# A change to a kernel

A Trainium2 kernel in raw Bass. Each change is traced through the code before it is run; then its result is given, and at the end why.

## The inputs

From the reference program:

~~~python
kernel_name = 'mk_macaron_d1_jaxref_r4_9f8d67'
~~~

The reference program's inputs, by name, type and shape:

~~~text
L0_attn_x: float32 [1, 4096, 256]
L0_attn_Wq: float32 [256, 256]
L0_attn_bq: float32 [256]
L0_attn_Wk: float32 [256, 256]
L0_attn_bk: float32 [256]
L0_attn_Wv: float32 [256, 256]
L0_attn_bv: float32 [256]
L0_attn_Wo: float32 [256, 256]
L0_attn_bo: float32 [256]
L0_ffn_router_weight: float32 [256, 8]
L0_ffn_gate_up_proj: float32 [8, 256, 512]
L0_ffn_gate_up_proj_bias: float32 [8, 512]
L0_ffn_down_proj: float32 [8, 256, 256]
L0_ffn_down_proj_bias: float32 [8, 256]
~~~

## The kernel

This version passes the check below. Parts that the changes do not touch are left out, as marked.

~~~python
from contextlib import ExitStack
import concourse.bass as bass
from concourse import mybir
ALU = mybir.AluOpType
ACT = mybir.ActivationFunctionType
AX = mybir.AxisListType
F32 = mybir.dt.float32
F32R = mybir.dt.float32r
BF16 = mybir.dt.bfloat16
I32 = mybir.dt.int32
U32 = mybir.dt.uint32
P = 128
T, H = 4096, 256
NT = T // P
NG = NT // 2
KC = H // P
E, I = 8, 256
F = 2 * I
TOPK = 2
HEADS, HD = 16, 16
ROT = 5
NQ = TOPK * NT
NS = T * TOPK // P + E
NP = NS // 2
FULL = T * TOPK // P + E - 1
RING = 4
QC = 8
QK = QC // 2
NQC = NQ // QC
PAD = 2
ROUND = 12582912.0
LIMIT, ALPHA = 7.0, 1.702
EPS = 1e-5
# ... lines 34 to 41 stand in the diff
C_SIN = C_COS + NT
C_P = C_SIN + NT * ROT
C_EPS = C_P + 2
C_E = C_EPS + 1
NCONST = C_E + E
NB = H
Q32, Q64 = 32, 64
WORK = 8192
def halves(s):
    return min(2, FULL - 2 * s) if isinstance(s, int) else 2
def turned(s):
    return s + 2
def evicted(s, u):
    return s + 1 if isinstance(s, int) and s < NP - 3 else NP - 3 + 2 * (s - NP + 3) + u + 1
def wait(eng, sem, n):
    if not (isinstance(n, int) and n <= 0):
        eng.wait_ge(sem, n)
def repeat(eng, count, body):
    body(0)
    with eng.Fori(1, count) as it:
        body(it)
def stages(eng, step):
    for g in range(4):
        step(g, g, 0)
    with eng.Fori(1, NG // 4 - 1) as it:
        for j in range(4):
            step(it * 4 + j, j, it)
    for g in range(NG - 4, NG):
        step(g, g % 4, g // 4)
class Steps:
# ... lines 72 to 93 left out
        self.n = base + (NG // 4 - 2) * per
        for g in range(NG - 4, NG):
            step(g, g % 4, g // 4)
    def loop(self, count, per, body):
        base = self.n
        body(0)
        with self.eng.Fori(1, count) as it:
            self.n, self.done_in_body = base + it * per, 0
            body(it)
            assert self.done_in_body == per, self.done_in_body
        self.n = base + count * per
def build(nc, x, Wq, bq, Wk, bk, Wv, bv, Wo, bo, Wr, Wup, bup, Wdn, bdn, consts, out):
    ctx = ExitStack()
    def sb(name, shape, dt):
        return ctx.enter_context(nc.sbuf_tensor(name, shape, dt))
    def sem(name):
        return ctx.enter_context(nc.semaphore(name))
    def scratch(name, shape, dt=F32):
        return nc.dram_tensor(name, shape, dt).ap()
    with ctx:
        xn_dram = [scratch(f"xn_dram{n}", [T, H]) for n in range(2)]
        y_dram = [scratch(f"y_dram{n}", [T * TOPK, H]) for n in range(2)]
        q_dram = scratch("q_dram", [P, NT, H])
        xs = sb("xs", [P, NT, H], F32)
        up_w = [sb(f"up_{h}", [P, KC, E, F], F32R) for h in ("hi", "lo")]
        dn_w = [sb(f"dn_{h}", [P, KC, E, H], F32R) for h in ("hi", "lo")]
        qk_w = [sb(f"qk_{h}", [P, KC, 2 * H], F32R) for h in ("hi", "lo")]
        wr = sb("wr", [P, KC, P - E + P], F32)
        biases = sb("biases", [P, NB], BF16)
        select = sb("select", [P, E + 1, P], BF16)
# ... lines 124 to 129 stand in the diff
        cst = sb("cst", [P, NCONST], F32)
# ... lines 131 to 137 stand in the diff
        parity = sb("parity", [P, NS], U32)
        slot_gate = sb("slot_gate", [P, RING, 2], F32)
        gidx = sb("gidx", [P, NS], U32)
        sidx = sb("sidx", [P, NS], U32)
        expert = sb("expert", [1, NS], I32)
        name_col = sb("name_col", [P, E], F32)
        small = sb("small", [P, 48], F32)
        bst = sb("bst", [P, 2, 2, 6], F32)
        sbmv = sb("sbmv", [P, 8], F32)
        work = sb("work", [P, WORK], F32)
        ps = ctx.enter_context(nc.psum_tensor("ps", [P, 8, 512], F32))
        ident = cst[:, C_ID:C_ID + P]
        def area(at, *shape, dt=F32):
            n = 1
            for d in shape:
                n *= d
            words = n // 2 if dt is BF16 else n
            assert at + words <= WORK
            v = work[:, at:at + words]
            if dt is not F32:
                v = v.bitcast(dt)
            names = "abcd"[:len(shape)]
            if len(shape) == 1:
                return v
            return v.rearrange(f"p ({' '.join(names)}) -> p {' '.join(names)}",
                               **dict(zip(names[1:], shape[1:])))
        iotaS = area(2048, P, 2, dt=BF16)
        iotaJ = area(7744, NS, 2, dt=BF16)
        span_mv = area(2560, 4, 8, 2)
        span_sd, span_inv, span_shift = [area(at, 4, 8) for at in (2624, 2656, 2944)]
        span_bst = area(2976, 8, 6)
# ... lines 169 to 175 stand in the diff
        xg = area(0, RING, 2, H + 1)
        glu = area(2056, 2, 2, I)
        upv = area(3080, 2, I)
        act_v = area(3592, 2, 2, I)
        ysb = area(4616, RING, 2, H)
        aTb = [[t[:, :, :, :] for t in pair] for pair in (aT, aT2)]
        ybuf = area(0, 4, 2, TOPK, H)
        xn_a = area(2048, 4, 2, H)
        qk = area(4096, 2, 2, 2 * H)
        rotr = area(6144, 2, 2 * HEADS, ROT)
        roti = area(6464, 2, 2 * HEADS, ROT)
        wv = area(6784, KC, H)
        wo = area(7296, KC, H)
        gT = area(516, KC, H)
        sT = area(1284, KC, P)
        first_hot, second_hot = [area(at, NT, E, dt=BF16) for at in (2560, 2688)]
        hots = area(2560, 2, NT, E, dt=BF16)
        ahead = area(2816, 2 * (PAD + NT) + 1, E, dt=BF16)
# ... lines 194 to 199 stand in the diff
        iint = area(6208, 256, dt=I32)
        bstage = area(2304, NB)
        x_loaded = [sem(f"x_loaded{c}") for c in range(4)]
        consts_loaded = sem("consts_loaded")
        router_loaded = sem("router_loaded")
        out_w_loaded = sem("out_w_loaded")
        raw_loaded = [sem(f"raw_loaded{e}") for e in range(RAW)]
        xn_odd = sem("xn_odd")
        logits_made, logit_T_made, logits_turned_made = sem("logits_made"), sem("logit_T_made"), sem("logits_turned_made")
        raw_hi = sem("raw_hi")
        raw_lo = sem("raw_lo")
        folded = sem("folded")
        up_hi = sem("up_hi")
        qk_loaded, qk_folded, qk_hi, qk_lo = sem("qk_loaded"), sem("qk_folded"), sem("qk_hi"), sem("qk_lo")
        bias_in = sem("bias_in")
        bias_loaded = sem("bias_loaded")
        bias_split = sem("bias_split")
        first_tile_in = sem("first_tile_in")
        consts_made = sem("consts_made")
        iotas_made = sem("iotas_made")
        dve_step = sem("dve_step")
        pool_step = sem("pool_step")
        pool_passed = sem("pool_passed")
        dve_passed = sem("dve_passed")
        class Norm:
            def __init__(self, n):
                s = self.s = lambda name: sem(f"{name}{n}")
                self.var, self.sd, self.norm_in, self.xn = s("var"), s("sd"), s("norm_in"), s("xn")
                self.x_T, self.x_hi, self.x_lo = s("x_T"), s("x_hi"), s("x_lo")
        class Layer(Norm):
# ... lines 230 to 236 stand in the diff
                self.hot_tile, self.hot, self.hot_hi = s("hot_tile"), s("hot"), s("hot_hi")
                self.name_col, self.names_T, self.names = s("name_col"), s("names_T"), s("names")
                self.hot_used, self.routed = s("hot_used"), s("routed")
                self.ones_in = s("ones_in")
                self.gathered = [s(f"gathered_{k}") for k in range(RING)]
                self.scattered = [s(f"scattered_{k}") for k in range(RING)]
                self.gu, self.glu, self.act = s("gu"), s("glu"), s("act")
                self.a_T, self.a_hi, self.a_lo = s("a_T"), s("a_hi"), s("a_lo")
                self.y_ps, self.y_sb = s("y_ps"), s("y_sb")
                self.y_loaded = [s(f"y_loaded_{j}") for j in range(4 if n else 2)]
                self.y_used = s("y_used")
        L = [Layer(0), Layer(1)]
        A = Norm(2)
        qk_ps, qk_sb, rot_parts, rot_done = sem("qk_ps"), sem("qk_sb"), sem("rot_parts"), sem("rot_done")
        rot_cos, g_used = sem("rot_cos"), sem("g_used")
        q_stored = [sem("q_stored_a"), sem("q_stored_b")]
        q_loaded = [sem(f"q_loaded_{j}") for j in range(4)]
        mid_pe, mid_dve, m_hi, m_lo = sem("mid_pe"), sem("mid_dve"), sem("m_hi"), sem("m_lo")
        q_T, q_hi, q_lo, o_ps, x_done = sem("q_T"), sem("q_hi"), sem("q_lo"), sem("o_ps"), sem("x_done")
        out_stored = sem("out_stored")
        block = ctx.enter_context(nc.Block())
        x_v = x.rearrange("b (p i) h -> p (b i) h", p=P)
        out_v = out.rearrange("b (p i) h -> p (b i) h", p=P)
        xn_v = [d.rearrange("(p i) h -> p i h", p=P) for d in xn_dram]
        y_v = [d.rearrange("(p i k) h -> p i k h", p=P, k=TOPK) for d in y_dram]
        def pair(v, g):
            return v[:, bass.ds(g * 2, 2)]
        def y_bank(s):
            return {NP - 3: 0, NP - 1: 1}.get(s, 7) if isinstance(s, int) else 7
        def hot(b):
            h, j, w = ((0, 512, 800), (6208, 6720, 1376))[b]
            return (area(h, QK, P, 2, dt=BF16), area(j, QK, NS, 2, dt=BF16),
                    area(w, 2, QK, NS * 2, dt=BF16).rearrange("p v k (j r) -> p v k j r", r=2))
        @block.sync
        def _(sp):
            sp.dma_start(cst[:, :], consts).then_inc(consts_loaded, 16)
# ... lines 273 to 280 stand in the diff
                up = raws[e % RAW][:, 0:KC * F].rearrange("p (c f) -> p c f", c=KC)
                loaded = raw_loaded[e % RAW]
                sp.dma_start(up[:, 1, :], Wup[e, P:2 * P, :]).then_inc(loaded, 16)
                sp.dma_start(up[SPLIT:P, 0, :], Wup[e, SPLIT:P, :]).then_inc(loaded, 16)
                sp.dma_start(up[1:SPLIT, 0, :], Wup[e, 1:SPLIT, :]).then_inc(loaded, 16)
                sp.dma_start(up[0:1, 0, :], up_bias[e:e + 1, :]).then_inc(loaded, 16)
# ... lines 287 to 300 stand in the diff
                load_folded(qk_raw[:, :, c:c + H], w, w_bias, qk_loaded)
                sp.dma_start(first_row[:, 0, c:c + H], w[0:1, :].to_broadcast([P, H])).then_inc(qk_loaded, 16)
            sp.dma_start(first_row[:, 1, 0:H], Wv[0:1, :].to_broadcast([P, H])).then_inc(qk_loaded, 16)
            def wait_scattered(n):
                for k in range(RING):
                    sp.wait_ge(L[n].scattered[k], 16 * sum(halves(s) for s in range(k, NP, RING)))
            wait_scattered(0)
            for b in range(2):
                sp.dma_start(ybuf[:, b], pair(y_v[0], b)).then_inc(L[0].y_loaded[b], 16)
            sp.wait_ge(qk_lo, 1)
            load_folded(wv, Wv, bv, out_w_loaded)
            sp.dma_start(wo, Wo.rearrange("(c p) o -> p c o", p=P)).then_inc(out_w_loaded, 16)
            with sp.Fori(0, NG // 2 - 1) as it:
                for b in range(2):
                    g = it * 2 + b
                    sp.wait_ge(L[0].y_used, g + 1)
                    sp.dma_start(ybuf[:, b], pair(y_v[0], g + 2)).then_inc(L[0].y_loaded[b], 16)
            for b in range(2):
                sp.wait_ge(q_stored[b], 16 * (NG // 2))
            sp.wait_ge(g_used, NG)
            for j in range(4):
                sp.dma_start(qin[:, j], pair(q_dram, j)).then_inc(q_loaded[j], 16)
            with sp.Fori(0, NG // 4 - 1) as it:
                for j in range(4):
                    g = it * 4 + j
                    sp.wait_ge(q_T, g + 1)
                    sp.dma_start(qin[:, j], pair(q_dram, g + 4)).then_inc(q_loaded[j], 16)
            wait_scattered(1)
            for j in range(4):
                sp.dma_start(ybuf[:, j], pair(y_v[1], j)).then_inc(L[1].y_loaded[j], 16)
            def finish(g, j, more):
                sp.wait_ge(L[1].y_used, g + 1)
                if more:
                    sp.dma_start(ybuf[:, j], pair(y_v[1], g + 4)).then_inc(L[1].y_loaded[j], 16)
                sp.dma_start(pair(out_v, g), pair(xs, g)).then_inc(out_stored, 16)
            with sp.Fori(0, NG // 4 - 1) as it:
                for j in range(4):
                    finish(it * 4 + j, j, True)
            for j in range(4):
                finish(NG - 4 + j, j, False)
            sp.wait_ge(out_stored, 16 * NG)
        @block.gpsimd
        def _(pool):
            st = Steps(pool, pool_step, pool_passed)
            st.done(nc.gpsimd.memset(wr[:, :, :], 0.0))
            pool.dma_start(wr[:, :, P - E:P], Wr.rearrange("(c p) e -> p c e", p=P)).then_inc(router_loaded, 16)
            numbers_v = numbers[:, :].rearrange("p (n k) -> p n k", k=2)
            def make_iotas():
                for k, (dst, n, pattern, base) in enumerate((
                        (iotaS, P, [[1, P], [0, 2]], 0),
                        (iotaJ, NS, [[1, NS], [0, 2]], 0),
                        (numbers_v, NQ // 2, [[2, NQ // 2], [1, 2]], 1))):
                    st.done(nc.gpsimd.iota(iint[:, 0:n * 2], pattern=pattern, base=base, channel_multiplier=0))
                    st.done(nc.gpsimd.tensor_copy(dst[:, :, :], iint[:, 0:n * 2].rearrange("p (a b) -> p a b", b=2)))
            st.mark(nc.gpsimd.memset(bstage, 0.0))
            make_iotas()
            pool.sem_inc(iotas_made, 1)
            def low(dst, src, hi):
                for a in range(KC):
                    for f in range(0, dst.shape[-1], H):
                        ins = nc.gpsimd.tensor_tensor(dst[:, a, f:f + H], src[:, a, f:f + H],
                                                      hi[:, a, f:f + H].bitcast(F32), ALU.subtract)
                return ins
            for e in range(E):
                pool.wait_ge(up_hi, KC * (e + 1))
                low(up_w[1][:, :, e, :], raws[e % RAW][:, 0:KC * F].rearrange("p (c f) -> p c f", c=KC), up_w[0][:, :, e, :])
                pool.wait_ge(raw_hi, e + 1)
                low(dn_w[1][:, :, e, :], raws[e % RAW][:, KC * F:KC * (F + H)].rearrange("p (c f) -> p c f", c=KC),
# ... lines 369 to 376 stand in the diff
                pool.wait_ge(l.routed, 1)
                def gather(s):
                    k = s % RING
                    for u in range(halves(s)):
                        pool.indirect_dma_start(xg[:, k, u, 1:H + 1], None, xn_dram[n],
                                                bass.IndirectOffsetOnAxis(ap=gidx[:, 2 * s + u:2 * s + u + 1], axis=0)
                                                ).then_inc(first_tile_in if s == 0 and u == 0 else l.gathered[k], 16)
                def scatter(s):
                    k = s % RING
                    for u in range(halves(s)):
                        pool.wait_ge(l.y_sb, evicted(s, u))
                        pool.indirect_dma_start(y_dram[n],
                                                bass.IndirectOffsetOnAxis(ap=sidx[:, 2 * s + u:2 * s + u + 1], axis=0),
                                                ysb[:, k, u, :], None, bounds_check=T * TOPK - 1,
                                                oob_is_err=False).then_inc(l.scattered[k], 16)
                for s in range(RING):
                    gather(s)
                for s in range(NP):
                    if s + RING < NP:
                        pool.wait_ge(l.x_lo, turned(s))
                        gather(s + RING)
                    if s >= 2:
                        scatter(s - 2)
                for s in range(NP - 2, NP):
                    scatter(s)
            experts(0)
            pool.wait_ge(qk_hi, 1)
            low(qk_w[1], qk_raw, qk_w[0]).then_inc(qk_lo, 1)
            def first_pass(g, j, it):
                if isinstance(g, int) and g >= NG - 2:
# ... lines 407 to 421 left out
        def _(act):
            def high_up(e, c):
                act.wait_ge(folded, e + 1)
                nc.scalar.activation(up_w[0][:, c, e, :], raws[e % RAW][:, c * F:(c + 1) * F], ACT.Copy).then_inc(up_hi, 1)
            def high_down(e):
                nc.scalar.activation(dn_w[0][:, :, e, :],
                                     raws[e % RAW][:, KC * F:KC * (F + H)].rearrange("p (c f) -> p c f", c=KC),
                                     ACT.Copy).then_inc(raw_hi, 1)
            def high_parts(e):
                for c in range(KC):
                    high_up(e, c)
                high_down(e)
            def sqrt_var(l, b, g):
                act.wait_ge(l.var, g + 1)
                nc.scalar.activation(small[:, 8 + 2 * b:10 + 2 * b],
                                     sbmv[:, 4 * b:4 * b + 4].rearrange("p (u c) -> p u c", c=2)[:, :, 1],
                                     ACT.Sqrt, bias=cst[:, C_EPS:C_EPS + 1]).then_inc(l.sd, 1)
            def normalise(l, dst, g, b, first=0):
                act.wait_ge(l.norm_in, g + 1)
                for u in range(2):
                    ins = nc.scalar.activation(dst[:, u, first:H],
                                               xs[:, bass.ds(g * 2 + u, 1), first:H].rearrange("p a h -> p (a h)"),
                                               ACT.Identity,
                                               bias=small[:, 2 * b + u:1 + 2 * b + u],
                                               scale=small[:, 12 + 2 * b + u:13 + 2 * b + u])
                ins.then_inc(l.xn, 1)
            def span_sqrt(c):
                act.wait_ge(L[0].var, c + 1)
                nc.scalar.activation(span_sd[:, c, :], span_mv[:, c, :, 1], ACT.Sqrt,
                                     bias=cst[:, C_EPS:C_EPS + 1]).then_inc(L[0].sd, 1)
            def span_normalise(g):
# ... lines 453 to 460 stand in the diff
                act.wait_ge(l.xn_T, g + 1)
# ... lines 462 to 468 stand in the diff
            def logits_out(n):
                act.wait_ge(logits_made, n * NG + NG)
                nc.scalar.activation(logit_T, ps[:, 6, 0:2 * P].rearrange("p (u t) -> p u t", u=2),
                                     ACT.Copy).then_inc(logit_T_made, 1)
            def norm_step(l, n, g, b):
                if n == 1 and not (isinstance(g, int) and g == NG - 1):
                    sqrt_var(l, 1 - b, g + 1)
                xn_out(l, n, g, b)
            span_sqrt(0)
            span_normalise(0)
            act.wait_ge(pool_step, 2)
            for q in (0, Q32, Q64):
                act.dma_start(bstage[q:q + E, :], bdn).then_inc(bias_loaded, 16)
                act.dma_start(bstage[q + E:q + E + 1, :], bo.rearrange("(a o) -> a o", a=1)).then_inc(bias_loaded, 16)
            span_normalise(1)
            for g in range(NG):
                if g % 4 == 1 and g + 3 < NG:
                    span_sqrt(g // 4 + 1)
                if g + 2 < NG:
                    span_normalise(g + 2)
                norm_step(L[0], 0, g, g % 2)
# ... lines 490 to 496 stand in the diff
                nc.scalar.activation(first_gate[:, :], small[:, 16:16 + NT], ACT.Sigmoid, scale=-1.0).then_inc(l.gated, 1)
                act.wait_ge(l.gated, 1)
                act.dma_start(xn_v[n][:, :, H - 1:H], first_gate[:, :, None],
                              allow_slow_non_contiguous=True).then_inc(l.gates_stored, 16)
                if n == 0:
                    high_parts(7)
                for ch in range(NQC):
                    act.wait_ge(l.hot_tile, ch + 1)
                    if ch >= 2:
                        act.wait_ge(l.hot_used, ch - 1)
                    _, ht, values = hot(ch % 2)
                    nc.scalar.activation(values[:, 1], ht, ACT.Copy, scale=cst[:, C_P:C_P + 1]).then_inc(l.hot_hi, 1)
                    if ch == 1:
                        act.wait_ge(l.names_T, 1)
                        nc.scalar.activation(expert[:, :], ps[0:1, 5, 0:NS], ACT.Copy).then_inc(l.names, 1)
            def experts(l):
                def x_hi_tile(b, u):
                    act.wait_ge(l.x_T, u + 1)
                    nc.scalar.activation(xT[0][:, b, u],
                                         ps[:, 5 * u, 0:KC * P].rearrange("p (c t) -> p c t", c=KC),
                                         ACT.Copy).then_inc(l.x_hi, 1)
                def x_hi(s, b):
                    act.wait_ge(l.x_T, turned(s))
                    n = halves(s)
                    nc.scalar.activation(xT[0][:, b, 0:n],
                                         ps[:, b, :].rearrange("p (u c t) -> p u c t", u=2, c=KC)[:, 0:n], ACT.Copy).then_inc(l.x_hi, 1)
                def a_hi(s, b):
                    act.wait_ge(l.a_T, s + 1)
                    wait(act, l.y_ps, s - 1)
# ... lines 526 to 528 left out
                def half_glu(s, b, u):
                    if u == 0:
                        wait(act, l.act, s - 1)
# ... lines 532 to 535 left out
                def y_out(s, k, rounds):
                    act.wait_ge(l.y_ps, s + 1)
                    wait(act, l.scattered[k], 32 * rounds)
# ... lines 539 to 590 left out
            def qk_out(g, b, k):
                wait(act, q_stored[b], 16 * k)
                wait(act, g_used, g - 1)
# ... lines 594 to 604 left out
            def store_q(g, b):
                act.wait_ge(rot_done, g + 1)
                act.dma_start(pair(q_dram, g), qk[:, b, :, 0:H]).then_inc(q_stored[b], 16)
            def first_pass(g, j, it):
                b, static = j % 2, isinstance(g, int)
                if not (static and g >= NG):
                    wait(act, g_used, g - 3)
# ... lines 612 to 634 left out
                                 ACT.Copy).then_inc(m_hi, 1)
            q_high(2, 0)
            sqrt_var(L[1], 0, 0)
            def second_pass(g, j, it):
                b = j % 2
                static = isinstance(g, int)
                if not (static and g + 3 >= NG):
                    q_high(g + 3, 1 - b)
                norm_step(L[1], 1, g, b)
            stages(act, second_pass)
            logits_out(1)
            gates(1)
            experts(L[1])
        @block.tensor
        def _(pe):
            def transpose4(bank, src, n=2):
                for u in range(n):
                    for c in range(KC):
                        k = (u * KC + c) * P
                        ins = nc.tensor.transpose(ps[:, bank, k:k + P], src[:, u, c * P:(c + 1) * P], ident)
                return ins
            def bias(out, e):
                nc.tensor.matmul(out, select[:, bass.ds(e, 1), :].rearrange("p a m -> p (a m)"), biases[:, :],
                                 start=True, stop=False)
            def product(out, st_hi, st_lo, mv_hi, mv_lo, stop, start=False):
                nc.tensor.matmul(out, st_hi, mv_hi, start=start, stop=False)
                nc.tensor.matmul(out, st_hi, mv_lo, start=False, stop=False)
                return nc.tensor.matmul(out, st_lo, mv_hi, start=False, stop=stop)
            pe.wait_ge(consts_loaded, 32)
            pe.wait_ge(consts_made, 1)
# ... lines 665 to 671 stand in the diff
                    for c in range(KC):
                        k = (c * 2 + u) * P
                        ins = nc.tensor.transpose(ps[:, g % 2, k:k + P], src[:, u, c * P:(c + 1) * P], ident)
                ins.then_inc(l.xn_T, 1)
            def logits(l, g):
                pe.wait_ge(l.xn_Tsb, g + 1)
                at = P - E - E * g
                for c in range(KC):
                    ins = nc.tensor.matmul(ps[:, 6, 0:2 * P], wr[:, c, at:at + P],
                                           xTf[:, g % 2, c].rearrange("p u t -> p (u t)"),
                                           start=g == 0 and c == 0, stop=g == NG - 1 and c == KC - 1,
                                           skip_group_check=True)
                ins.then_inc(logits_made, 1)
            def logits_turned(n):
                pe.wait_ge(logit_T_made, n + 1)
                by_tile = ps[:, 4, 0:NT * E].rearrange("p (g u e) -> p u g e", u=2, e=E)
                for u in range(2):
                    ins = nc.tensor.transpose(by_tile[:, u], logit_T[:, u, :], ident)
                ins.then_inc(logits_turned_made, 1)
            def layer_norm_loop(l):
                xn_transpose(l, 0)
                for g in range(NG):
                    if g < NG - 1:
                        xn_transpose(l, g + 1)
                    logits(l, g)
                logits_turned(0)
            def route(l):
                pe.wait_ge(l.mask, 1)
                m, four = [t.rearrange("p i e -> p (i e)") for t in (both_hot[:, PAD:, :], four_hot)]
                nc.tensor.matmul(ps[:, 2, 0:(NT + 1) * E], upper[:, :], m, start=True, stop=False)
                for i in range(0, NT, 4):
                    ins = nc.tensor.matmul(ps[:, 2, (i + 1) * E:(NT + 1) * E], ones[:, :], four[:, 0:(NT - i) * E],
                                           start=False, stop=i == NT - 4)
# ... lines 705 to 723 left out
            def experts(l):
# ... lines 725 to 736 left out
                def x_transpose_tile(u):
                    if u == 0:
                        pe.wait_ge(first_tile_in, 16 * (2 if l is L[1] else 1))
# ... lines 740 to 754 left out
                def a_transpose(s, b):
                    pe.wait_ge(l.act, s + 1)
                    wait(pe, l.a_lo, s)
                    transpose4(6, act_v[:, b], halves(s)).then_inc(l.a_T, 1)
                def down(s, b, e):
                    pe.wait_ge(l.a_lo, s + 1)
                    if y_bank(s) == 7:
                        wait(pe, l.y_sb, min(s, NP - 3) if isinstance(s, int) else s)
# ... lines 763 to 817 left out
            def a_in(g, j):
                pe.wait_ge(A.xn, g + 1)
# ... lines 820 to 869 left out
            def attend(g, b):
                for u in range(2):
                    o = ps[:, 4 + b, u * H:(u + 1) * H]
                    if u == 0:
                        wait(pe, x_done, g - 1)
# ... lines 875 to 902 left out
        def _(dve):
# ... lines 904 to 926 left out
            def fold(e):
                dve.wait_ge(raw_loaded[e % RAW], 96 * (e // RAW + 1))
                fold_rows(raws[e % RAW][:, 0:KC * F].rearrange("p (c f) -> p c f", c=KC),
                          first_rows[e % RAW]).then_inc(folded, 1)
# ... lines 931 to 937 left out
            def moments(l, g, b):
                st.hold()
                for u in range(2):
                    ins = v.bn_stats(bst[:, b, u, :], xs[:, bass.ds(g * 2 + u, 1), :].rearrange("p a h -> p (a h)"))
# ... lines 942 to 949 left out
            def normalise(l, dst, g, b, inverted):
                st.need(inverted)
                for u in range(2):
                    ins = v.tensor_scalar(dst[:, u, 0:H], xs[:, bass.ds(g * 2 + u, 1), :].rearrange("p a h -> p (a h)"),
                                          mv[b][u][:, 0:1], small[:, 12 + 2 * b + u:13 + 2 * b + u],
                                          ALU.subtract, ALU.mult)
                ins.then_inc(l.xn, 1)
            def scale_and_shift(l, g, b):
                wait(dve, l.xn, g - 1)
# ... lines 959 to 962 left out
            def select_tiles():
                lo, n = 0, NT
                wide = [P, n, E]
                tiles_in = slice(lo, lo + n)
                lg = ps[:, 4, 0:NT * E].rearrange("p (i e) -> p i e", e=E)
                eiota = cst[:, None, C_E:C_E + E].to_broadcast(wide)
                for k, one_hot in enumerate((first_hot, second_hot)):
                    best, at = top[:, k, tiles_in], pick[:, tiles_in]
                    st.done(v.tensor_reduce(best, lg, AX.X, ALU.max))
                    st.done(v.tensor_tensor(equal, lg, best[:, :, None].to_broadcast(wide), ALU.is_equal))
                    st.done(v.scalar_tensor_tensor(out=candidate, in0=equal, scalar=-float(E), in1=eiota,
                                                   op0=ALU.mult, op1=ALU.add))
                    st.done(v.tensor_reduce(at, candidate, AX.X, ALU.min))
                    st.done(v.tensor_tensor(one_hot[:, tiles_in, :], candidate, at[:, :, None].to_broadcast(wide),
                                            ALU.is_equal))
                    if k == 0:
                        st.done(v.scalar_tensor_tensor(out=logit[:, :, :], in0=one_hot[:, tiles_in, :], scalar=MASKED, in1=lg,
                                                       op0=ALU.mult, op1=ALU.add))
                        lg = logit[:, :, :]
                st.done(v.tensor_tensor(both_hot[:, PAD:PAD + n, :], first_hot[:, tiles_in, :], second_hot[:, tiles_in, :],
                                        ALU.add))
                st.done(v.tensor_tensor(two_hot[:, PAD:, :], both_hot[:, PAD:PAD + n, :], both_hot[:, PAD - 1:PAD + n - 1, :],
                                        ALU.add))
                st.done(v.tensor_tensor(four_hot, two_hot[:, PAD:, :], two_hot[:, PAD - 2:PAD + n - 2, :], ALU.add))
            def span_moments(c):
                dve.wait_ge(x_loaded[c], 16)
                st.hold()
                for t in range(8):
                    ins = v.bn_stats(span_bst[:, t, :], xs[:, 8 * c + t, :])
                st.done(ins)
                st.hold()
                for t in range(8):
                    ins = v.bn_aggr(span_mv[:, c, t, :], span_bst[:, t, :])
                ins.then_inc(L[0].var, 1)
            def span_shifts(c):
                dve.wait_ge(L[0].sd, c + 1)
                st.done(v.reciprocal(span_inv[:, c, :], span_sd[:, c, :]))
                v.scalar_tensor_tensor(out=span_shift[:, c, :], in0=span_mv[:, c, :, 0], scalar=-1.0,
                                       in1=span_inv[:, c, :], op0=ALU.mult, op1=ALU.mult).then_inc(L[0].norm_in, 1)
# ... lines 1002 to 1010 stand in the diff
            span_moments(0)
            span_shifts(0)
            span_normalise(0)
# ... lines 1014 to 1043 stand in the diff
                placed = area(1024, 2, NT, E)
                prod = area(1536, NT, E)
                pos = area(7136, NT, TOPK)
                by_128 = area(7200, NQ)
                posb = area(7328, 2, NQ, dt=BF16)
                tiles = area(7400, 2, 16)
                by_tile_rows = area(7440, E)
                nam = area(7460, 2, NS)
                dve.wait_ge(logits_turned_made, n + 1)
                dve.wait_ge(iotas_made, n + 1)
                st.mark(v.memset(ahead[:, 0:PAD, :], 0.0))
                st.mark(v.memset(ahead[:, PAD + NT:2 * PAD + NT + 1, :], 0.0))
# ... lines 1056 to 1063 stand in the diff
                dve.wait_ge(l.prefix, 1)
                st.done(v.tensor_scalar(by_tile_rows, ps[:, 2, NT * E:(NT + 1) * E], (P - 1) / 2, 1.0 / P, ALU.add,
                                        ALU.mult))
                st.done(v.tensor_scalar(tiles[:, 0, 8:16], by_tile_rows, ROUND, -ROUND, ALU.add, ALU.add))
                c = 0
                for d in (1, 2, 4):
                    st.done(v.tensor_tensor(tiles[:, 1 - c, 8:16], tiles[:, c, 8:16], tiles[:, c, 8 - d:16 - d],
                                            ALU.add))
                    c = 1 - c
                before = tiles[:, c, 7:15]
                st.done(v.scalar_tensor_tensor(out=prod, in0=before[:, None, :].to_broadcast([P, NT, E]), scalar=float(P),
                                               in1=ps[:, 2, 0:NT * E].rearrange("p (i e) -> p i e", e=E),
                                               op0=ALU.mult, op1=ALU.add))
                st.done(v.tensor_tensor(placed, hots, prod[:, None].to_broadcast([P, 2, NT, E]), ALU.mult))
                st.done(v.tensor_reduce(pos.rearrange("p i k -> p k i"), placed, AX.X, ALU.add))
                rows = pos.rearrange("p i k -> p (i k)")
                st.done(v.tensor_scalar(by_128, rows, -(P - 1) / 2, 1.0 / P, ALU.add, ALU.mult))
                st.done(v.tensor_scalar(posb[:, 0, :], by_128, ROUND, -ROUND, ALU.add, ALU.add))
                st.done(v.scalar_tensor_tensor(out=posb[:, 1, :], in0=posb[:, 0, :], scalar=-float(P), in1=rows,
                                               op0=ALU.mult, op1=ALU.add))
                st.done(v.tensor_scalar(name_col[:, 1:E], before[:, 1:E], 2.0, cst[:, C_P:C_P + 1], ALU.mult, ALU.is_le))
                v.tensor_reduce(name_col[:, 0:1], name_col[:, 1:E], AX.X, ALU.add).then_inc(l.name_col, 1)
                for ch in range(NQC):
                    if ch >= 2:
                        dve.wait_ge(l.hot_used, ch - 1)
                    hs, ht, values = hot(ch % 2)
                    def column(src, n):
                        return src[:, ch * QC:(ch + 1) * QC].rearrange("p (k r) -> p k r", r=2)[:, :, None, :].to_broadcast(
                            [P, QK, n, 2])
                    v.tensor_tensor(ht, iotaJ[:, None].to_broadcast([P, QK, NS, 2]), column(posb[:, 0, :], NS),
# ... lines 1094 to 1114 left out
            def experts(l):
# ... lines 1116 to 1137 left out
                def clip(s, b, u):
                    if u == 0:
                        wait(dve, l.act, s)
# ... lines 1141 to 1144 left out
                def activate(s, b, between=None):
                    n = halves(s)
                    ins = clip(s, b, 0)
                    if between is not None:
# ... lines 1149 to 1169 left out
                if l is L[0]:
# ... lines 1171 to 1179 left out
            def combine(l, g, j, k, between=None):
                dve.wait_ge(l.y_loaded[j], 16 * (k + 1))
                def add(c):
                    return v.tensor_tensor(pair(xs, g), pair(xs, g), ybuf[:, j, :, c, :], ALU.add)
                first = st.mark(add(0))
                if between is not None:
# ... lines 1186 to 1194 left out
            def rotate(g, b):
                dve.wait_ge(qk_sb, g + 1)
                wait(dve, rot_done, g)
# ... lines 1198 to 1255 left out
            def add_out(g, b):
                dve.wait_ge(o_ps, g + 1)
                xr = pair(xs, g)
                v.tensor_tensor(xr, xr, ps[:, 4 + b, :].rearrange("p (u h) -> p u h", u=2), ALU.add).then_inc(x_done, 1)
            def second_pass(g, j, it):
# ... lines 1261 to 1265 left out
                wait(dve, l1.xn_stored[b], 16 * k)
                normalise(l1, xn_r[:, b], g, b, inverted)
# ... lines 1268 to 1286 left out
def constants():
# ... lines 1288 to 1296 left out
    c[:, C_COS:C_COS + NT] = np.cos(angles[:, 0]).reshape(P, NT)
    c[:, C_SIN:C_SIN + NT * ROT] = np.sin(angles).reshape(P, NT * ROT)
# ... lines 1299 to 1316 left out
~~~

## The check

Each version is built for the chip and then run in the instruction-level simulator with its race detector on. The run must end, and the outputs must be finite and agree with the reference within bounds. A version can fail by a data race, a semaphore race, a deadlock, NaN or inf, wrong values, a read of memory that it has not written, or a refusal by the build. The simulator fills memory that was never written with NaN and refuses most reads of bytes that still belong to an earlier tile.

## Change 1, to the kernel above

~~~diff
--- before.py
+++ after.py
@@ -34,8 +34,9 @@
 GLU_LIMIT = 6.9999536
 MASKED = -3.0e38
 SKIP = 16384.0
-WEIGHTS_AT = {3: 0, 6: 1, 9: 2, 11: 3, 13: 4, 15: 5}
+WEIGHTS_AT = {3: 0, 5: 1, 7: 2, 9: 3, 11: 4, 13: 5, 15: 6}
 RAW = 3
+ROWS = 5
 SPLIT = 16
 C_ID, C_UP, C_BLK = 0, P, 2 * P
 C_COS = 3 * P
@@ -124,6 +125,7 @@
         first_row = sb("first_row", [P, 2, F], F32)
         up_bias = sb("up_bias", [E, F], F32)
         raw_c = sb("raw_c", [P, 1536], F32)
+        rows_c = sb("rows_c", [P, 2, H], F32)
         xT = [sb(f"xT_{h}", [P, 2, 2, KC, P], F32R) for h in ("hi", "lo")]
         aT = [sb(f"aT_{h}", [P, 2, KC, P], F32R) for h in ("hi", "lo")]
         aT2 = [sb(f"aT2_{h}", [P, 2, KC, P], F32R) for h in ("hi", "lo")]
@@ -131,7 +133,6 @@
         ones = sb("ones", [P, P], BF16)
         numbers = sb("numbers", [P, NQ], BF16)
         upper = sb("upper", [P, P], BF16)
-        logit = sb("logit", [P, NT, E], F32)
         first_gate = sb("first_gate", [P, NT], F32)
         sign = sb("sign", [P, NS], F32)
         second = sb("second", [P, NS], F32)
@@ -169,7 +170,7 @@
         logit_T = area(2688, 2, P)
         first_rows = [first_row[:, b, :] for b in range(2)] + [area(6208, F)]
         raws = [area(3136, 1536), area(4672, 1536), raw_c[:, :]]
-        xn_f = [area(at, 2, H) for at in (0, 512, 6720, 7232)]
+        xn_f = [area(at, 2, H) for at in (0, 512, 6720, 7232)] + [rows_c[:, :, :]]
         qk_raw = area(7168, KC, 2 * H)
         xn_r = area(0, 2, 2, H)
         xTf = area(1024, 2, KC, 2, P)
@@ -194,6 +195,7 @@
         both_hot, two_hot = ahead[:, 0:PAD + NT + 1, :], ahead[:, PAD + NT + 1:, :]
         four_hot = area(1024, NT, E, dt=BF16)
         equal, candidate = [area(at, NT, E) for at in (1536, 1792)]
+        logit = area(7816, NT, E)
         top = area(2176, 2, NT)
         pick = area(2240, NT)
         qin = area(3136, 4, 2, H)
@@ -230,7 +232,7 @@
             def __init__(self, n):
                 super().__init__(n)
                 s = self.s
-                self.xn_stored = [s(f"xn_stored_{j}") for j in range(2 if n else 4)]
+                self.xn_stored = [s(f"xn_stored_{j}") for j in range(2 if n else ROWS)]
                 self.xn_T, self.xn_Tsb = s("xn_T"), s("xn_Tsb")
                 self.mask, self.prefix, self.gap, self.gated = s("mask"), s("prefix"), s("gap"), s("gated")
                 self.gates_stored = s("gates_stored")
@@ -273,8 +275,6 @@
             def load_x(c):
                 sp.dma_start(xs[:, 8 * c:8 * c + 8, :], x_v[:, 8 * c:8 * c + 8, :]).then_inc(x_loaded[c], 16)
             sp.dma_start(up_bias[:, :], bup).then_inc(consts_loaded, 16)
-            for c in range(4):
-                load_x(c)
             def load_raw(e):
                 if e >= RAW:
                     sp.wait_ge(raw_lo, e - RAW + 1)
@@ -287,14 +287,21 @@
                 sp.dma_start(first_rows[e % RAW], Wup[e, 0:1, :].to_broadcast([P, F])).then_inc(loaded, 16)
                 sp.dma_start(raws[e % RAW][:, KC * F:KC * (F + H)].rearrange("p (c f) -> p c f", c=KC),
                              Wdn[e].rearrange("(c p) f -> p c f", p=P)).then_inc(loaded, 16)
+            load_x(0)
+            load_x(1)
             sp.wait_ge(bias_in, 1)
+            load_raw(0)
+            load_x(2)
+            load_raw(1)
+            load_x(3)
             sp.wait_ge(iotas_made, 1)
+            sp.wait_ge(L[0].xn, RAW)
             def load_folded(dst, w, w_bias, loaded):
                 sp.dma_start(dst[:, 1, :], w[P:2 * P, :]).then_inc(loaded, 16)
                 sp.dma_start(dst[SPLIT:P, 0, :], w[SPLIT:P, :]).then_inc(loaded, 16)
                 sp.dma_start(dst[1:SPLIT, 0, :], w[1:SPLIT, :]).then_inc(loaded, 16)
                 sp.dma_start(dst[0:1, 0, :], w_bias.rearrange("(a o) -> a o", a=1)).then_inc(loaded, 16)
-            for e in range(E):
+            for e in range(2, E):
                 load_raw(e)
             sp.wait_ge(L[0].x_T, turned(RING))
             for w, w_bias, c in ((Wq, bq, 0), (Wk, bk, H)):
@@ -369,8 +376,8 @@
                     dn_w[0][:, :, e, :]).then_inc(raw_lo, 1)
             def experts(n):
                 l = L[n]
-                for stored in l.xn_stored:
-                    pool.wait_ge(stored, 16 * (NG // len(l.xn_stored)))
+                for k, stored in enumerate(l.xn_stored):
+                    pool.wait_ge(stored, 16 * len(range(k, NG, len(l.xn_stored))))
                 pool.wait_ge(l.gates_stored, 16)
                 pool.wait_ge(l.hot_used, NQC)
                 nc.gpsimd.memset(xg[:, :, :, 0:1], 1.0).then_inc(l.ones_in, 1)
@@ -453,8 +460,8 @@
                 c = g // 4
                 act.wait_ge(L[0].norm_in, c + 1)
                 t = 2 * (g % 4)
-                wait(act, L[0].xn_stored[g % 4], 16 * (g // 4))
-                nc.scalar.activation(xn_f[g % 4][:, 0, :], xs[:, 2 * g, :], ACT.Identity,
+                wait(act, L[0].xn_stored[g % ROWS], 16 * (g // ROWS))
+                nc.scalar.activation(xn_f[g % ROWS][:, 0, :], xs[:, 2 * g, :], ACT.Identity,
                                      bias=span_shift[:, c, t:t + 1],
                                      scale=span_inv[:, c, t:t + 1]).then_inc(L[0].xn, 1)
             def xn_out(l, n, g, b):
@@ -462,7 +469,7 @@
                 if n == 1:
                     act.dma_start(pair(xn_v[n], g)[:, :, 0:H - 1], xn_r[:, b, :, 1:H]).then_inc(l.xn_stored[b], 16)
                 else:
-                    act.dma_start(pair(xn_v[n], g)[:, :, 0:H - 1], xn_f[g % 4][:, :, 1:H]).then_inc(l.xn_stored[g % 4], 16)
+                    act.dma_start(pair(xn_v[n], g)[:, :, 0:H - 1], xn_f[g % ROWS][:, :, 1:H]).then_inc(l.xn_stored[g % ROWS], 16)
                 wait(act, logits_made, n * NG + g - 1)
                 nc.scalar.activation(xTf[:, b], ps[:, b, :].rearrange("p (c u t) -> p c u t", u=2, c=KC),
                                      ACT.Copy).then_inc(l.xn_Tsb, 1)
@@ -490,7 +497,6 @@
                 if g in WEIGHTS_AT:
                     high_parts(WEIGHTS_AT[g])
             logits_out(0)
-            high_parts(6)
             def gates(n):
                 l = L[n]
                 act.wait_ge(l.gap, 1)
@@ -665,7 +671,7 @@
             pe.wait_ge(router_loaded, 16)
             def xn_transpose(l, g):
                 pe.wait_ge(l.xn, g + 1)
-                src = xn_r[:, g % 2] if l is L[1] else xn_f[g % 4]
+                src = xn_r[:, g % 2] if l is L[1] else xn_f[g % ROWS]
                 for u in range(2):
                     if l is L[0] and u == 1:
                         pe.wait_ge(xn_odd, g + 1)
@@ -1002,9 +1008,9 @@
             def span_normalise(g):
                 c, t = g // 4, 2 * (g % 4) + 1
                 dve.wait_ge(L[0].norm_in, c + 1)
-                wait(dve, L[0].xn_T, g - 3)
-                wait(dve, L[0].xn_stored[g % 4], 16 * (g // 4))
-                v.tensor_scalar(xn_f[g % 4][:, 1, :], xs[:, 2 * g + 1, :], span_inv[:, c, t:t + 1],
+                wait(dve, L[0].xn_T, g - ROWS + 1)
+                wait(dve, L[0].xn_stored[g % ROWS], 16 * (g // ROWS))
+                v.tensor_scalar(xn_f[g % ROWS][:, 1, :], xs[:, 2 * g + 1, :], span_inv[:, c, t:t + 1],
                                 span_shift[:, c, t:t + 1], ALU.mult, ALU.add).then_inc(xn_odd, 1)
             shift_up_bias()
             make_select()
@@ -1014,30 +1020,30 @@
             span_normalise(1)
             span_moments(1)
             span_normalise(2)
+            span_normalise(3)
             span_shifts(1)
-            span_normalise(3)
             fold(0)
             span_normalise(4)
+            span_normalise(5)
             span_moments(2)
-            span_normalise(5)
+            span_normalise(6)
+            span_normalise(7)
             span_shifts(2)
-            span_normalise(6)
             fold(1)
-            span_normalise(7)
+            span_normalise(8)
             span_moments(3)
-            span_normalise(8)
+            span_normalise(9)
+            span_normalise(10)
             span_shifts(3)
-            span_normalise(9)
             fold(2)
-            span_normalise(10)
-            fold(3)
             span_normalise(11)
             span_normalise(12)
+            fold(3)
+            span_normalise(13)
             fold(4)
-            span_normalise(13)
             span_normalise(14)
+            span_normalise(15)
             fold(5)
-            span_normalise(15)
             fold(6)
             def route(n):
                 l = L[n]
@@ -1056,8 +1062,8 @@
                 select_tiles()
                 v.engine_nop().then_inc(l.mask, 1)
                 v.tensor_tensor(small[:, 16:16 + NT], top[:, 1, :], top[:, 0, :], ALU.subtract).then_inc(l.gap, 1)
-                for stored in l.xn_stored:
-                    dve.wait_ge(stored, 16 * (NG // len(l.xn_stored)))
+                for k, stored in enumerate(l.xn_stored):
+                    dve.wait_ge(stored, 16 * len(range(k, NG, len(l.xn_stored))))
                 if n == 0:
                     fold(7)
                 v.memset(tiles[:, :, 0:8], 0.0)
~~~

### Trace

**1. Inventory, hunk by hunk.**
- Constants: `WEIGHTS_AT` becomes `{3: 0, 5: 1, 7: 2, 9: 3, 11: 4, 13: 5, 15: 6}`; `ROWS = 5` is new.
- SBUF: `rows_c` [P, 2, H] F32 is added, and the tensor `logit` is removed.
- `xn_f` gains `rows_c` as a fifth buffer; `logit` becomes `area(7816, NT, E)`.
- Layer 0's `xn_stored` goes from 4 to 5 semaphores.
- SP: the x loads are split and interleaved with `load_raw(0)` and `load_raw(1)`; a wait on `L[0].xn` for `RAW` is added; the later loop starts at e=2.
- Pool: the totals of the waits on `xn_stored` are counted per buffer.
- ACT: `span_normalise` and `xn_out` index by `ROWS`; `high_parts(6)` after `logits_out(0)` goes.
- PE: the source of `xn_transpose` indexes by `ROWS`.
- DVE: `span_normalise` waits and indexes use `ROWS`, the order of spans and folds changes, and route's waits on `xn_stored` are recounted.

**2. Does SBUF still hold it?** In bytes per partition:
- xs 32768, up_w 65536, dn_w 32768, qk_w 8192, wr 1984, biases 512, select 2304: 144064.
- first_row 4096, up_bias 2048, raw_c 6144, rows_c 2048, xT 8192, aT 4096, aT2 4096: 174784.
- cst, 587 words: 2348, giving 177132.
- ones 256, numbers 128, upper 256, first_gate 128, sign 288, second 288: 178476.
- parity 288, slot_gate 32, gidx 288, sidx 288, expert 288, name_col 32, small 192, bst 96, sbmv 32: 180012.
- work 32768: 212780.

The Trainium skill's SBUF page gives 224 KiB less 16 KiB of DMA descriptor scratch, which is 212992. The sum fits with at most 212 bytes left. Padding cst to 32 bytes takes 20 of them. The margin is thin, and any further reserve by the builder is not shown.

**3. Does the moved `logit` meet live data?** It covers words 7816 to 8072, below WORK = 8192. `iotaJ` holds 72 words from 7744 and ends at 7816 exactly. `xn_f[3]` ends at 7744, `wo` at 7808 and `nam` at 7604. `qk_raw` covers 7168 to 8192, but SP loads it only after `sp.wait_ge(L[0].x_T, turned(RING))`, which comes after layer 0's routing. The first write is the k == 0 `scalar_tensor_tensor`, before the read through `lg`. No collision follows.

**4. May raws 0 and 1 be loaded before `iotas_made`?** `iint` is 6208 to 6464. `raws[0]` is 3136 to 4672 and `raws[1]` ends at 6208, while their first rows lie in `first_row`. Only `first_rows[2]` at 6208 overlaps `iint`, and `load_raw(2)` still follows `sp.wait_ge(iotas_made, 1)`. The increment of `bias_in` is in omitted lines, so its dependence on x chunks 2 and 3 cannot be traced.

**5. Can the new SP wait for three `L[0].xn` stall?** ACT issues `span_normalise(0)`, `(1)`, and `(2)` at g=0. All three need `norm_in` 1 from `span_shifts(0)`, which needs only x chunk 0, and no weight. The wait is met.

**6. Five-deep ring of `xn_f`.** At g=5 buffer 0 is reused. ACT and DVE wait for `xn_stored[0]` at 16, the store of g=0. DVE waits for `xn_T` at g-4 = 1, the transpose of g=0. At g=15 the wait is 48 on semaphore 0, the stores of 0, 5 and 10. The final totals are 4, 3, 3, 3, 3 stores, which `len(range(k, NG, 5))` gives. ACT's own write of row 0 is preceded at g=5 by loop trip 3, whose `xn_out(3)` waits for `xn_T` 4 in trip order, so the transpose of g=0 is past. The ring is ordered.

**7. Do the weight steps on ACT agree with the fold order on DVE?** ACT's loop body is, in order: `if g % 4 == 1 and g + 3 < NG: span_sqrt(g // 4 + 1)`, `span_normalise(g + 2)`, `norm_step`, then `if g in WEIGHTS_AT: high_parts(WEIGHTS_AT[g])`. `high_up(e, c)` begins with `act.wait_ge(folded, e + 1)`.

The new DVE order is: moments 0, shifts 0, normalise 0 and 1, moments 1, normalise 2 and 3, shifts 1, fold 0, normalise 4 and 5, moments 2, normalise 6 and 7, shifts 2, fold 1, normalise 8, moments 3, normalise 9 and 10, shifts 3, fold 2.

- g=1: `span_sqrt(1)` raises `sd` to 2.
- g=3: `high_parts(0)` needs `folded` 1. Fold 0 is behind `span_shifts(1)`, which waits for `sd` 2. That is already there.
- g=5: `span_sqrt(2)` raises `sd` to 3, then `high_parts(1)` needs `folded` 2. Fold 1 is behind `span_shifts(2)`, which waits for `sd` 3. This passes.
- g=6: `span_normalise(8)` needs `norm_in` 3, given by shifts 2.
- g=7: `span_normalise(9)` also needs `norm_in` 3 and passes; `norm_step` for 7 runs; then `high_parts(2)` waits for `folded` 3.

**8. Who supplies `folded` 3?** `fold(2)` increments it, and it stands after `span_shifts(3)` on DVE. `span_shifts(3)` opens with `dve.wait_ge(L[0].sd, c + 1)`, so it needs `sd` 4. The fourth increment comes from `span_sqrt(3)`, which ACT issues only at g=9, since 9 // 4 + 1 = 3. ACT is still at g=7, held in `act.wait_ge(folded, 3)`.

Could another instruction raise `L[0].sd`? `sqrt_var` increments `l.sd`, but `norm_step` calls it only when `n == 1`, and the other printed call passes `L[1]`. The value stays at 3. Each engine has one instruction stream and takes its waits in order, so neither can step over its wait. The cycle is ACT g=7, then DVE `span_shifts(3)`, then ACT g=9.

**9. Was the cycle absent before?** The old table had weight 2 at g=9, after that trip's `span_sqrt(3)`. Weight 1 at g=6 followed `span_sqrt(2)` at g=5. Moving weight 2 to g=7 puts it ahead of its square root, while the new DVE list keeps fold 2 behind shifts 3.

**10. Remaining places.** Raw buffer reuse still goes through `raw_lo`. Weight 6 at g=15 needs fold 6, which follows normalise 15 and no later ACT step. With `high_parts(6)` removed, each of weights 0 to 7 is still produced once.

**11. Weighing.** The circular wait of steps 7 and 8 holds on every schedule and rests on printed lines alone. The thin space margin of step 2 is only a possible earlier refusal by the build. The forecast is a deadlock, with ACT waiting on `folded` 3 and DVE on `L[0].sd` 4.

Verdict before the run: it deadlocks (chance of passing: 3 in 100).

### Result

The version deadlocked.

~~~text
DeadlockException: Deadlock detected!
simulate(): machine quiescent with 59 timeline(s) still parked — deadlock:
  core 0 I-1654: parked on SemWait { wait: SyncWait { sync_type: semaphore, id: 116, ant_name: Some("folded"), wait_mode: sem_ge_imm, wait_value: Some(3), wait_reg: None }, receive_overhead_ns: 8 }
  core 0 I-3023: parked on SemWait { wait: SyncWait { sync_type: semaphore, id: 145, ant_name: Some("xn_Tsb0"), wait_mode: sem_ge_imm, wait_value: Some(9), wait_reg: None }, receive_overhead_ns: 29 }
[cut]
~~~

## Trying a fix

Steps 7 and 8 of the trace found this fault: I-1654 waiting for `folded` 3 is ACT in `high_parts(2)` at g=7. I-3023 waiting for `xn_Tsb0` 9 is PE in `logits` at g=8, stalled behind it. The message is cut before any `sd` line.

~~~diff
--- before.py
+++ after.py
@@ -1035,6 +1035,6 @@
             span_normalise(9)
             span_normalise(10)
+            fold(2)
             span_shifts(3)
-            fold(2)
             span_normalise(11)
             span_normalise(12)
~~~

`fold(2)` now stands ahead of the wait for `sd` 4. Before it, normalise 10 needs only `xn_T` 6 and the store of g=5, both reached before ACT's weight 2. Its loads need no `raw_lo`. Folds 3 to 6 follow waits that trips up to 9, 11, 13 and 15 meet before their weights. No space or count changes. A hidden race later, over the moved `logit` or the early loads, is the remaining risk, and looks small. Chance of passing: 88 in 100.

The patched version passed the check.

The pass confirms that ACT's trip 7 can get its third fold; the patched version was not run on a chip. The patch cures the fault, at the price of `span_shifts(3)` standing behind the loads of weight 2. Delaying weight 2 in `WEIGHTS_AT` would give up part of the change.

The forecast's "needs only `xn_T` 6 and the store of g=5" is false: normalise 10 also waits for `norm_in` 3, which `span_shifts(2)` supplies, and for the store of g=0.

## Why change 1 failed

The rule comes from the code and the Trainium skill's overview, which gives each engine its own instruction stream: a wait that blocks a stream also blocks that stream's later increments, so a chip would hang too (not run). What protected these lines before was the place of weight 2 in ACT's loop, after that trip's square root; the order on DVE alone did not.

The trace in hindsight. The forecast was right, and by the real cause, in steps 7 and 8.

False parts:
- Step 5, "ACT issues `span_normalise(0)`, `(1)`, and `(2)` at g=0": 0 and 1 stand before the loop; only 2 is issued in trip 0. The same step's "which needs only x chunk 0" leaves out `sd` 1: `span_shifts(0)` waits for it, and ACT's `span_sqrt(0)` supplies it ahead of all three. The wait for three is still met.
- Step 6, "preceded at g=5 by loop trip 3, whose `xn_out(3)` waits for `xn_T` 4": `span_normalise(5)` is issued in trip 3 ahead of that trip's `norm_step`. The last `xn_T` wait before it is for 3, in trip 2. It still covers the transpose of g=0.

The space sum recounts to 212780, leaving at most 212 bytes. The failing version built, and the patched version keeps those buffers, which closes that doubt. Step 4 left `bias_in` open on omitted lines; the pass shows no stall there.

To carry over. When work that waits on another engine moves earlier in its own stream, list every wait ahead of the awaited increment on that engine, and check that none needs, directly or through a third engine, an increment which the first engine issues only after the moved work.
